# A change to a kernel

A Trainium2 kernel in Tile for eight cores. Each change is traced through the code before it is run; then its result is given, and at the end why.

## The inputs

From the reference program:

~~~python
kernel_name = 'mk_flamingo_gated_d1_seqx_r4_d6f9ee'
~~~

The reference program's inputs, by name, type and shape, before any split over the cores:

~~~text
x: bfloat16 [16, 100, 512]
ctx_512: bfloat16 [16, 361, 128]
g_xattn: bfloat16 [1]
g_ffn: bfloat16 [1]
L0_xattn_Wq: bfloat16 [512, 512]
L0_xattn_Wkv_expand: bfloat16 [1024, 128]
L0_xattn_Wout: bfloat16 [512, 512]
L0_ffn_router_w: bfloat16 [512, 8]
L0_ffn_gate_w: bfloat16 [8, 512, 1024]
L0_ffn_up_w: bfloat16 [8, 512, 1024]
L0_ffn_down_w: bfloat16 [8, 1024, 512]
~~~

## The kernel

This version passes the check below.

~~~python
from contextlib import ExitStack
from concourse import bass, libnrt, mybir
from concourse.kernels.custom_comms.operand import get_peer_info
BF = mybir.dt.bfloat16
F32 = mybir.dt.float32
AF = mybir.ActivationFunctionType
ALU = mybir.AluOpType
AX = mybir.AxisListType
T = 100
H = 512
NH = 16
HD = 32
NE = 8
NI = 1024
C = 128
GROUPS = [list(range(8))]
NEG = -1.0e30
OFF = 200
A = 32
FW = 528
def input_shard_spec():
    all8 = ("core_a", "core_b", "hbm")
    return {
        "x": (all8, None, None),
        "ctx_512": (all8, None, None),
    }
def kernel(tc, ins, outs):
    with ExitStack() as st:
        emit(tc, st, ins, outs[0])
def emit(tc, st, ins, out):
    nc = tc.nc
    cst = st.enter_context(tc.sbuf_pool(name="cst", bufs=1))
    wk = st.enter_context(tc.sbuf_pool(name="wk", bufs=2))
    pp_ = st.enter_context(tc.psum_pool(name="ps", bufs=2))
    BUFS = {"tp": 2, "s": 2, "mm": 2, "pr": 2}
    def ps(shape, dt, tag):
        return pp_.tile(shape, dt, name=tag, tag=tag, bufs=BUFS[tag])
    def sb(shape, dt, name):
        return cst.tile(shape, dt, name=name)
    x, ctx = ins["x"], ins["ctx_512"]
    x_sb = sb([T, 2, H], BF, "x_sb")
    ctx_sb = sb([T, 2, 128], BF, "ctx_sb")
    wq_sb = [sb([128, 2, H], BF, f"wq_sb{i}") for i in range(2)]
    wkv_sb = sb([128, 8, 128], BF, "wkv_sb")
    wo_sb = sb([128, 4, H], BF, "wo_sb")
    rw_sb = sb([128, 4, NE], BF, "rw_sb")
    g_sb = sb([128, 2], BF, "g_sb")
    gw = sb([128, 4, NI], BF, "gw")
    uw = sb([128, 4, NI], BF, "uw")
    dw = sb([128, 8, H], BF, "dw")
    wq_v = ins["L0_xattn_Wq"][:, :].rearrange("(o p) f -> p o f", p=128)
    wkv_v = ins["L0_xattn_Wkv_expand"][:, :].rearrange("(h p o) f -> h p o f", h=2, p=128)
    nc.sync.dma_start(out=x_sb[:, 0, :], in_=x[0])
    nc.sync.dma_start(out=wkv_sb[:, 0:4], in_=wkv_v[0])
    nc.sync.dma_start(out=ctx_sb[:], in_=ctx[:, 0:T, :].rearrange("b p f -> p b f"))
    nc.sync.dma_start(out=wq_sb[0][:], in_=wq_v[:, 0:2])
    nc.sync.dma_start(out=x_sb[:, 1, :], in_=x[1])
    nc.sync.dma_start(out=wq_sb[1][:], in_=wq_v[:, 2:4])
    nc.sync.dma_start(out=wkv_sb[:, 4:8], in_=wkv_v[1])
    nc.sync.dma_start(out=rw_sb[:], in_=ins["L0_ffn_router_w"][:, :].rearrange("(o p) f -> p o f", p=128))
    nc.sync.dma_start(out=wo_sb[:], in_=ins["L0_xattn_Wout"][:, :].rearrange("(o p) f -> p o f", p=128))
    nc.sync.dma_start(out=g_sb[:, 0:1], in_=ins["g_xattn"][:].unsqueeze(0).broadcast_to([128, 1]))
    nc.sync.dma_start(out=g_sb[:, 1:2], in_=ins["g_ffn"][:].unsqueeze(0).broadcast_to([128, 1]))
    pid = nc.sync.partition_id()
    nc.sync.dma_start(out=gw[:], in_=ins["L0_ffn_gate_w"][bass.ds(pid, 1)].rearrange("e (o p) f -> p (e o) f", p=128))
    nc.sync.dma_start(out=uw[:], in_=ins["L0_ffn_up_w"][bass.ds(pid, 1)].rearrange("e (o p) f -> p (e o) f", p=128))
    nc.sync.dma_start(out=dw[:], in_=ins["L0_ffn_down_w"][bass.ds(pid, 1)].rearrange("e (o p) f -> p (e o) f", p=128))
    idn = sb([128, 128], BF, "idn")
    zw = sb([128, 256], BF, "zw")
    warm = sb([128, 1], F32, "warm")
    mask1 = sb([T, 4, T], BF, "mask1")
    k_bd = [sb([128, 4, 4, T], BF, f"k_bd{b}") for b in range(2)]
    xT = [sb([128, 4, T], BF, f"xT{b}") for b in range(2)]
    w2 = sb([128, 4, NE], BF, "w2")
    selB = sb([104, 4, T], BF, "selB")
    ltri = sb([128, 128], BF, "ltri")
    ones = sb([128, 128], BF, "ones")
    v_aug = sb([T, 2, NH, HD + 1], BF, "v_aug")
    mhalf = sb([T, 2], F32, "mhalf")
    rhsB = [[sb([104, T], BF, f"rhsB{b}{m}") for m in range(4)] for b in range(2)]
    pT = [sb([T, NH, 128], BF, f"pT{b}") for b in range(2)]
    iotaL = sb([T, 2, 8, 16], BF, "iotaL")
    iotaC = sb([128, C], BF, "iotaC")
    rank8 = sb([T, NE], F32, "rank8")
    tg = sb([128, 2], F32, "tg")
    xn = sb([T, 2, H], BF, "xn")
    xnT = sb([128, 4, 2, T], BF, "xnT")
    wqT = sb([128, 4, H], BF, "wqT")
    woT = sb([128, 4, H], BF, "woT")
    wkvT = sb([128, 8, 128], BF, "wkvT")
    ctxT = sb([128, 2, T], BF, "ctxT")
    qT = [sb([128, 4, T], BF, f"qT{b}") for b in range(2)]
    rwc = sb([128, 4, NE], BF, "rwc")
    x2 = sb([T, 2, H], F32, "x2")
    xn2 = sb([T, 2, H], BF, "xn2")
    oh = sb([T, 2, NE], BF, "oh")
    pg = sb([T, 2], F32, "pg")
    tx = [sb([128, 2, FW], BF, f"tx{b}") for b in range(2)]
    rx = [sb([128, 2, FW], BF, f"rx{b}") for b in range(2)]
    ty = [[sb([128, 2, 256], BF, f"ty{b}{u}") for u in range(2)] for b in range(2)]
    ry = [[sb([128, 2, 256], BF, f"ry{b}{u}") for u in range(2)] for b in range(2)]
    HALVES = [slice(0, T // 2), slice(T // 2, T)]
    PIECES = [[(u, slice(0, T)) for u in range(2)], [(u, r) for u in range(2) for r in HALVES]]
    fin = [[sb([T, 8, 256], BF, f"fin{b}{k}") for k in range(len(PIECES[b]))] for b in range(2)]
    selT = [sb([128, 2, T], BF, f"selT{b}") for b in range(2)]
    COMPUTE = (mybir.EngineType.PE, mybir.EngineType.Activation, mybir.EngineType.DVE, mybir.EngineType.Pool)
    st.enter_context(tc.manual_schedule(engines=set(COMPUTE)))
    def copy(eng, out, in_):
        if eng == "a":
            nc.scalar.copy(out, in_)
        elif eng == "v":
            nc.vector.tensor_copy(out, in_)
        else:
            nc.gpsimd.tensor_copy(out, in_)
    def dummies(t, n, cols=128):
        for _ in range(n):
            nc.tensor.matmul(t, lhsT=zw[:, 0:t.shape[0]], rhs=zw[:, 0:cols], start=True, stop=True, skip_group_check=True)
    def fill(n, tag):
        dummies(ps([128, 128], F32, tag)[:], n)
    def step(g, n=1):
        for _ in range(n):
            next(g)
    def run(*gens):
        gens = list(gens)
        while gens:
            for g in list(gens):
                if next(g, g) is g:
                    gens.remove(g)
    nc.gpsimd.memset(mask1[:], 0.0)
    nc.vector.memset(zw[:], 0.0)
    nc.vector.memset(idn[:], 0.0)
    nc.vector.memset(selB[:], 0.0)
    nc.vector.memset(k_bd[0][:], 0.0)
    nc.vector.memset(mhalf[:], -0.5)
    nc.vector.memset(ones[:], 1.0)
    nc.scalar.activation(warm[:], zw[:, 0:1], AF.Exp)
    nc.scalar.copy(k_bd[1][:].rearrange("p m j t -> p (m j t)"), zw[:, 0:1].broadcast_to([128, 16 * T]))
    nc.gpsimd.affine_select(out=idn[:], in_=idn[:], pattern=[[-1, 128]], compare_op=ALU.not_equal, fill=1.0, base=0, channel_multiplier=1)
    nc.gpsimd.affine_select(out=mask1[:], in_=mask1[:], pattern=[[0, 4], [-1, T]], compare_op=ALU.is_ge, fill=NEG, base=0, channel_multiplier=1)
    nc.gpsimd.affine_select(out=selB[:], in_=selB[:], pattern=[[0, 4], [-1, T]], compare_op=ALU.not_equal, fill=1.0, base=-4, channel_multiplier=1)
    nc.gpsimd.affine_select(out=selB[0:4], in_=selB[0:4], pattern=[[-1, 4], [0, T]], compare_op=ALU.not_equal, fill=1.0, base=0, channel_multiplier=1)
    def mask_rows(b, m):
        nc.gpsimd.memset(rhsB[b][m][:], 0.0)
        nc.gpsimd.affine_select(out=rhsB[b][m][:], in_=rhsB[b][m][:], pattern=[[1, T]], compare_op=ALU.is_ge, fill=NEG, base=4, channel_multiplier=-1)
    fill(18, "pr")
    nmr = [sb([T, 1], F32, f"nmr{b}") for b in range(2)]
    rs = [sb([T, 1], F32, f"rs{b}") for b in range(2)]
    mv = [sb([T, 2], F32, f"mv{b}") for b in range(2)]
    def stats(b, src):
        s_ = wk.tile([T, 6], F32, name="stats")
        nc.vector.bn_stats(s_[:], src)
        yield
        nc.vector.bn_aggr(mv[b][:], s_[:])
        yield
        nc.vector.tensor_scalar(rs[b][:], mv[b][:, 1:2], 1e-5, None, ALU.add)
        nc.gpsimd.tensor_tensor(rs[b][:], rs[b][:], mhalf[:, 0:1], ALU.pow)
        yield
    def norm_in(b, eng=nc.vector):
        eng.tensor_scalar(xn[:, b, :], x_sb[:, b, :], mv[b][:, 0:1], rs[b][:], ALU.subtract, ALU.mult)
    def norm_in_T(b, eng):
        tp = ps([128, 4, T], BF, "mm")
        for k in range(4):
            nc.tensor.transpose(tp[:, k, :], xn[:, b, k * 128:(k + 1) * 128], idn[0:T, 0:T])
        copy(eng, xnT[:, :, b, :], tp[:])
    def wT_steps(dst, src, o, eng, tag="tp"):
        tp = ps([128, 4, 128], BF, tag)
        for k in range(4):
            nc.tensor.transpose(tp[:, k, :], src[:, k * 128:(k + 1) * 128], idn[:])
        yield
        copy(eng, dst[:, :, o * 128:(o + 1) * 128], tp[:])
        yield
    def wT_group(*args):
        run(wT_steps(*args))
    def q_proj(b, plan):
        m = 0
        for size, eng in plan:
            pq = ps([128, size, T], F32, "mm")
            for i in range(size):
                for k in range(4):
                    nc.tensor.matmul(pq[:, i, :], lhsT=wqT[:, k, (m + i) * 128:(m + i + 1) * 128], rhs=xnT[:, k, b, :], start=(k == 0), stop=(k == 3))
            yield
            if eng == "a":
                nc.scalar.mul(qT[b][:, m:m + size], pq[:], HD ** -0.5)
            else:
                nc.vector.tensor_scalar(qT[b][:, m:m + size], pq[:], HD ** -0.5, None, ALU.mult)
            m += size
            yield
    def wkv_T(hf, eng, tag="tp"):
        tp = ps([128, 4, 128], BF, tag)
        for k in range(4):
            nc.tensor.transpose(tp[:, k, :], wkv_sb[:, hf * 4 + k, :], idn[:])
        copy(eng, wkvT[:, hf * 4:hf * 4 + 4].rearrange("l m r -> l (m r)").rearrange("l (p o) -> l o p", o=4), tp[:])
    def ctx_T(eng, tag="tp"):
        tp = ps([128, 2, T], BF, tag)
        for b in range(2):
            nc.tensor.transpose(tp[:, b, :], ctx_sb[:, b, :], idn[0:T, 0:T])
        copy(eng, ctxT[:], tp[:])
    def k_proj(b, m2, engs, tag):
        pk = ps([128, 2, T], F32, tag)
        for i in range(2):
            nc.tensor.matmul(pk[:, i, :], lhsT=wkvT[:, 2 * m2 + i, :], rhs=ctxT[:, b, :], start=True, stop=True)
        yield
        for j in range(4):
            copy(engs[j], k_bd[b][32 * j:32 * j + 32, 2 * m2:2 * m2 + 2, j], pk[32 * j:32 * j + 32])
            yield
    def x_T(b, eng):
        tp = ps([128, 4, T], BF, "tp")
        for k in range(4):
            nc.tensor.transpose(tp[:, k, :], x_sb[:, b, k * 128:(k + 1) * 128], idn[0:T, 0:T])
        copy(eng, xT[b][:], tp[:])
    vp = {}
    def v_mm(b, tag):
        vp[b] = ps([T, H], F32, tag)
        nc.tensor.matmul(vp[b][:], lhsT=ctxT[:, b, :], rhs=wkvT[:, 4:8, :].rearrange("p a b -> p (a b)"), start=True, stop=True)
    def v_copy(b, eng):
        copy(eng, v_aug[:, b, :, 0:HD], vp[b][:].rearrange("p (h d) -> p h d", d=HD))
    def router_constants():
        pm = ps([128, NE], F32, "tp")
        for k in range(4):
            nc.tensor.matmul(pm[:], lhsT=ones[:], rhs=rw_sb[:, k, :], start=(k == 0), stop=(k == 3))
        nc.vector.scalar_tensor_tensor(rwc[:], pm[:].unsqueeze(1).broadcast_to([128, 4, NE]), -1.0 / H, rw_sb[:], ALU.mult, ALU.add)
    def exchange(dst, src, ns, stream, **kw):
        with tc.collective(replica_groups=GROUPS, shared_outs=[dst], sems=1, stream=stream) as cc:
            (recv,) = cc.sems
            inc = cc.remote_dma_broadcast_einops(dst, src, remote_sem=recv, **kw)
            cc.wait_inc(recv, inc, acquire=[dst], expected_ns=ns)
    def to_rank0(b, src):
        with tc.collective(replica_groups=GROUPS, shared_outs=[t[:] for t in fin[b]], sems=len(fin[b]), stream="f") as cc:
            for arm in tc.SwitchCoreId([mybir.EngineType.Pool], n=256):
                me = arm.logical % 8
                first = arm.logical - me
                def physical(rank):
                    p = libnrt.logical_to_physical_core_id(first + rank, arm.node_id_4, trn_type="TRN2")
                    return type(arm.pa).from_phys(p, node_id=arm.node_id_4)
                peer = get_peer_info(arm.pa, physical(0))
                for k, (u, r) in enumerate(PIECES[b]):
                    cc.remote_dma(fin[b][k][r, me, :], src[u][r], remote_sem=cc.sems[k], pid=peer.peer_pid, routing_id=peer.peer_routing_id, dma_engine_mask=peer.peer_dma_mask)
                if me == 0:
                    n = sum(bin(get_peer_info(physical(r), physical(0)).peer_dma_mask).count("1") for r in range(8))
                    for k, (u, r) in enumerate(PIECES[b]):
                        cc.wait_inc(cc.sems[k], n, acquire=[fin[b][k][r]], expected_ns=2500)
    negm = [sb([T, NH], BF, f"negm{b}") for b in range(2)]
    o_sb = [sb([T, NH, HD], BF, f"o_sb{b}") for b in range(2)]
    oT = [sb([128, 4, T], BF, f"oT{b}") for b in range(2)]
    pr = [None, None]
    mx = [sb([T, 8], F32, f"mx{b}") for b in range(2)]
    sel = [sb([T, 2, 8, 16], BF, f"sel{b}") for b in range(2)]
    s1p = {}
    def s1_a(b, m, tag="s"):
        p = s1p[b, m] = ps([T, 4, T], F32, tag)
        nc.tensor.matmul(p[:], lhsT=idn[0:T, 0:T], rhs=mask1[:], start=True, stop=False, skip_group_check=True)
    def s1_b(b, m):
        nc.tensor.matmul(s1p[b, m][:], lhsT=qT[b][:, m, :], rhs=k_bd[b][:, m], start=False, stop=True, skip_group_check=True)
    def s1_mm(b, m, tag="s"):
        s1_a(b, m, tag)
        s1_b(b, m)
    def s1_max(b, m):
        nc.vector.tensor_reduce(negm[b][:, 4 * m:4 * m + 4], s1p[b, m][:], axis=AX.X, op=ALU.max, negate=True)
    def negT(b, m, eng):
        tp = ps([4, T], BF, "tp")
        nc.tensor.transpose(tp[:], negm[b][:, 4 * m:4 * m + 4], idn[0:T, 0:T])
        copy(eng, rhsB[b][m][0:4, :], tp[:])
    s2p = {}
    def s2_a(b, m, tag="pr"):
        p = s2p[b, m] = ps([T, 4, T], F32, tag)
        for j in range(4):
            nc.tensor.matmul(p[:, j, :], lhsT=k_bd[b][:, m, j, :], rhs=qT[b][:, m, :], start=(j == 0), stop=False, skip_group_check=True)
    def s2_b(b, m):
        p = s2p[b, m]
        for j in range(4):
            nc.tensor.matmul(p[:, j, :], lhsT=selB[:, j, :], rhs=rhsB[b][m][:], start=False, stop=(j == 3), skip_group_check=True)
        nc.scalar.activation(pT[b][:, 4 * m:4 * m + 4, 0:T], p[:], AF.Exp)
    po = {}
    def pv_mm(b, hf, tag, warmers=0):
        po[hf] = ps([128, 8, HD + 1], F32, tag)
        dummies(po[hf][:, 0:3, :].rearrange("p a b -> p (a b)"), warmers, 3 * HD + 3)
        for i in range(8):
            h = hf * 8 + i
            nc.tensor.matmul(po[hf][:, i, :], lhsT=pT[b][:, h, :], rhs=v_aug[:, b, h, :], start=True, stop=True)
    def pv_norm(b, hf):
        rc = wk.tile([T, 8, 1], F32, name="rc")
        nc.vector.reciprocal(rc[:], po[hf][0:T, :, HD:HD + 1])
        yield
        nc.vector.tensor_tensor(o_sb[b][:, hf * 8:hf * 8 + 8, :], po[hf][0:T, :, 0:HD], rc[:].broadcast_to([T, 8, HD]), ALU.mult)
        yield
    def o_T(b, hf, eng, tag="tp"):
        tp = ps([128, 2, T], BF, tag)
        of = o_sb[b][:].rearrange("p h d -> p (h d)")
        for k in range(2):
            c = (2 * hf + k) * 128
            nc.tensor.transpose(tp[:, k, :], of[:, c:c + 128], idn[0:T, 0:T])
        dst = oT[b][:, 2 * hf:2 * hf + 2, :]
        if eng == "a":
            nc.scalar.activation(dst, tp[:], AF.Copy, scale=tg[:, 0:1])
        else:
            nc.vector.tensor_scalar(dst, tp[:], tg[:, 0:1], None, ALU.mult)
    def o_res(b, tag, warmers=0):
        pr[b] = ps([T, H], F32, tag)
        dummies(pr[b][:, 0:128], warmers)
        nc.tensor.matmul(pr[b][:], lhsT=idn[0:T, 0:T], rhs=x_sb[:, b, :], start=True, stop=False)
    def o_proj(b, ks=range(4)):
        for k in ks:
            nc.tensor.matmul(pr[b][:], lhsT=oT[b][:, k, :], rhs=woT[:, k, :], start=False, stop=(k == 3))
    def stats2(b):
        yield from stats(b, pr[b][:])
        yield
        nc.vector.tensor_scalar(nmr[b][:], mv[b][:, 0:1], rs[b][:], -1.0, ALU.mult, ALU.mult)
    def router_W2():
        pw = ps([128, 4, NE], F32, "tp")
        for k in range(4):
            for o in range(4):
                nc.tensor.matmul(pw[:, k, :], lhsT=wo_sb[:, o, k * 128:(k + 1) * 128], rhs=rwc[:, o, :], start=(o == 0), stop=(o == 3))
        nc.vector.tensor_copy(w2[:], pw[:])
    lgs = [None, None]
    def router_mm(b, warmers=0):
        lg = ps([T, 128], F32, "tp")
        dummies(lg[:], warmers)
        lg = lgs[b] = lg[:, 0:NE]
        for k in range(4):
            nc.tensor.matmul(lg, lhsT=xT[b][:, k, :], rhs=rwc[:, k, :], start=(k == 0), stop=False)
        for k in range(4):
            nc.tensor.matmul(lg, lhsT=oT[b][:, k, :], rhs=w2[:, k, :], start=False, stop=(k == 3))
    def router(b):
        lg = lgs[b]
        nc.vector.max(mx[b][:], lg)
        yield
        cand = wk.tile([T, NE], F32, name="cand")
        nc.vector.scalar_tensor_tensor(cand[:], lg, mx[b][:, 0:1], rank8[:], ALU.is_equal, ALU.mult)
        yield
        mx2 = wk.tile([T, 8], F32, name="mx2")
        nc.vector.max(mx2[:], cand[:])
        yield
        nc.vector.tensor_scalar(oh[:, b, :], cand[:], mx2[:, 0:1], None, ALU.is_equal)
        yield
    def norm2(b):
        nc.scalar.activation(xn2[:, b, :], x2[:, b, :], AF.Identity, bias=nmr[b][:], scale=rs[b][:])
    def keep_x2(b):
        nc.scalar.copy(x2[:, b, :], pr[b][:])
    def place(b, warmers=0):
        pp = ps([T, 128], F32, "tp")
        dummies(pp[:], warmers)
        nc.tensor.matmul(pp[:, 0:NE], lhsT=ltri[0:T, 0:T], rhs=oh[:, b, :], start=True, stop=True)
        pv = wk.tile([T, NE], F32, name="pv")
        nc.vector.scalar_tensor_tensor(pv[:], oh[:, b, :], -float(OFF), pp[:, 0:NE], ALU.mult, ALU.add)
        yield
        for h in range(2):
            nc.vector.tensor_tensor(sel[b][:, h], iotaL[:, h], pv[:].unsqueeze(2).broadcast_to([T, 8, 16]), ALU.is_equal)
            yield
    def dispatch(b, tags, warmers=0):
        sf = sel[b][:].rearrange("p h e a -> p h (e a)")
        for h in range(2):
            pd = ps([128, H], F32, tags[h])
            if h == 0:
                dummies(pd[:, 0:128], warmers)
            nc.tensor.matmul(pd[:], lhsT=sf[:, h, :], rhs=xn2[:, b, :], start=True, stop=True)
            copy("av"[h], tx[b][:, h, 0:H], pd[:])
        pf = ps([128, 2, 1 + NE], F32, "tp")
        for h in range(2):
            nc.tensor.matmul(pf[:, h, 0:1], lhsT=sf[:, h, :], rhs=ones[0:T, 0:1], start=True, stop=True)
            nc.tensor.matmul(pf[:, h, 1:1 + NE], lhsT=ones[0:T, :], rhs=oh[:, b, :], start=True, stop=True)
        nc.scalar.copy(tx[b][:, :, H:H + 1 + NE], pf[:])
        exchange(rx[b][:], tx[b][:], 2500, "d", rearrange="R (S a) h f -> S (R a) h f")
    def after(b):
        th = wk.tile([T, 1], F32, name="th")
        nc.gpsimd.tensor_scalar(th[:], mx[b][:, 0:1], rs[b][:], 0.5, ALU.mult, ALU.mult)
        nc.scalar.activation(th[:], th[:], AF.Tanh)
        nc.gpsimd.tensor_scalar(th[:], th[:], 0.5, 0.5, ALU.mult, ALU.add)
        nc.gpsimd.tensor_tensor(pg[:, b:b + 1], th[:], tg[0:T, 1:2], ALU.mult)
    def sel_T(b):
        sf = sel[b][:].rearrange("p h e a -> p h (e a)")
        tp = ps([128, 2, T], BF, "tp")
        for h in range(2):
            nc.tensor.transpose(tp[:, h, :], sf[:, h, :], idn[0:T, 0:T])
        nc.vector.tensor_copy(selT[b][:], tp[:])
    sel2 = [sb([128, 2, C], BF, f"selC{b}") for b in range(2)]
    xgT = [sb([128, 4, C], BF, f"xgT{b}") for b in range(2)]
    sT = [sb([128, 2, 128], BF, f"sT{b}") for b in range(2)]
    hT = [sb([128, 8, C], BF, f"hT{b}") for b in range(2)]
    y = [sb([C, H], BF, f"y{b}") for b in range(2)]
    def m_place(b, warmers=0):
        fl = rx[b][:, :, H]
        pp = ps([128, 128], F32, "tp")
        dummies(pp[:], warmers)
        nc.tensor.matmul(pp[:, 0:2], lhsT=ltri[:], rhs=fl, start=True, stop=False, skip_group_check=True)
        nc.tensor.matmul(pp[:, 1:2], lhsT=ones[:], rhs=rx[b][:, 0, H:H + 1], start=False, stop=True, skip_group_check=True)
        pv = wk.tile([128, 2], F32, name="pv2")
        nc.vector.scalar_tensor_tensor(pv[:], fl, -float(OFF), pp[:, 0:2], ALU.mult, ALU.add)
        yield
        for h in range(2):
            nc.vector.tensor_scalar(sel2[b][:, h, :], iotaC[:], pv[:, h:h + 1], None, ALU.is_equal)
            yield
    def m_gather(b, tag, warmers=0):
        for u in range(2):
            xg = ps([128, 2, C], F32, tag)
            if u == 0:
                dummies(xg[:, 0, :], warmers)
            for i in range(2):
                f = 2 * u + i
                for h in range(2):
                    nc.tensor.matmul(xg[:, i, :], lhsT=rx[b][:, h, f * 128:(f + 1) * 128], rhs=sel2[b][:, h, :], start=(h == 0), stop=(h == 1))
            copy("va"[u], xgT[b][:, 2 * u:2 * u + 2], xg[:])
    def m_selT(b):
        tp = ps([128, 2, 128], BF, "tp")
        for h in range(2):
            nc.tensor.transpose(tp[:, h, :], sel2[b][:, h, :], idn[:])
        nc.vector.tensor_copy(sT[b][:], tp[:])
    def m_up(b, q):
        tag = "pr" if q == 0 else "s"
        g_ps = ps([128, 4, C], F32, tag)
        u_ps = ps([128, 4, C], F32, tag)
        sg = wk.tile([128, 4, C], F32, name="sg")
        for (w, p_) in ((gw, g_ps), (uw, u_ps)):
            for i in range(4):
                it = q * 4 + i
                for f in range(4):
                    nc.tensor.matmul(p_[:, i, :], lhsT=w[:, f, it * 128:(it + 1) * 128], rhs=xgT[b][:, f, :], start=(f == 0), stop=(f == 3))
                if w is gw and i == 3:
                    nc.scalar.activation(sg[:], g_ps[:], AF.Silu)
                yield
        nc.vector.tensor_tensor(hT[b][:, q * 4:q * 4 + 4, :], sg[:], u_ps[:], ALU.mult)
        yield
    yp = {}
    def m_down(b, u):
        yp[u] = ps([C, 256], F32, "mm")
        down(b, u, 0)
    def down(b, u, q):
        cols = slice(u * 256, u * 256 + 256)
        for it in range(4 * q, 4 * q + 4):
            nc.tensor.matmul(yp[u][:], lhsT=hT[b][:, it, :], rhs=dw[:, it, cols], start=(it == 0), stop=(it == 7))
        if q == 1:
            copy("aa"[u], y[b][:, cols], yp[u][:])
    def m_return(b, u):
        cols = slice(u * 256, u * 256 + 256)
        if b == 0:
            pe = ps([128, 2, 256], F32, "mm")
            for h in range(2):
                nc.tensor.matmul(pe[:, h, :], lhsT=sT[b][:, h, :], rhs=y[b][:, cols], start=True, stop=True)
            copy("av"[u], ty[b][u][:], pe[:])
            return
        for h in range(2):
            pe = ps([128, 256], F32, "pr" if u == 0 else "s")
            nc.tensor.matmul(pe[:], lhsT=sT[b][:, h, :], rhs=y[b][:, cols], start=True, stop=True)
            copy("va"[h], ty[b][u][:, h, :], pe[:])
    def send_back(b):
        with tc.collective(replica_groups=GROUPS, shared_outs=[ry[b][0][:], ry[b][1][:]], sems=2, stream="r") as cc:
            inc = [cc.remote_dma_broadcast_einops(ry[b][u][:], ty[b][u][:], remote_sem=cc.sems[u], rearrange="R (S a) h f -> S (R a) h f") for u in range(2)]
            for u in range(2):
                cc.wait_inc(cc.sems[u], inc[u], acquire=[ry[b][u][:]], expected_ns=2500)
    over = sb([128, 2], F32, "over")
    flag = sb([1, 1], mybir.dt.int32, "flag")
    viol = [sb([128, NE], BF, f"viol{b}") for b in range(2)]
    def check_slots(b):
        nc.vector.tensor_scalar(viol[b][:], rx[b][:, 0, H + 1:H + 1 + NE], float(A), 4096.0, ALU.is_gt, ALU.mult)
    def check_counts(b):
        pc = ps([128, 2, NE], F32, "tp")
        nc.tensor.matmul(pc[:, 0, :], lhsT=ones[:], rhs=rx[b][:, 0, H + 1:H + 1 + NE], start=True, stop=True)
        nc.tensor.matmul(pc[:, 1, :], lhsT=ones[:], rhs=viol[b][:], start=True, stop=True)
        nc.vector.tensor_reduce(over[:, b:b + 1], pc[:], axis=AX.XY, op=ALU.max)
    def any_over():
        nc.vector.tensor_scalar(flag[:], over[0:1, 0:1], over[0:1, 1:2], 16.0 * C, ALU.max, ALU.is_gt)
    def all_experts():
        acc = sb([T, 2, H], F32, "acc")
        ohf = sb([T, 2, NE], F32, "ohf")
        hf = sb([128, 8, 2 * T], BF, "hf")
        zf = sb([T, 2, 2, 256], BF, "zf")
        nc.vector.tensor_copy(ohf[:], oh[:])
        for b in range(2):
            tp = ps([128, 4, T], BF, "tp")
            for k in range(4):
                nc.tensor.transpose(tp[:, k, :], xn2[:, b, k * 128:(k + 1) * 128], idn[0:T, 0:T])
            nc.vector.tensor_copy(xnT[:, :, b, :], tp[:])
        for e in range(NE):
            for w, name in ((gw, "gate"), (uw, "up"), (dw, "down")):
                nc.gpsimd.dma_start(out=w[:], in_=ins[f"L0_ffn_{name}_w"][e].rearrange("(o p) f -> p o f", p=128))
            for it in range(8):
                g_ps = ps([128, 2 * T], F32, "s")
                u_ps = ps([128, 2 * T], F32, "pr")
                for w, p_ in ((gw, g_ps), (uw, u_ps)):
                    for f in range(4):
                        nc.tensor.matmul(p_[:], lhsT=w[:, f, it * 128:(it + 1) * 128], rhs=xnT[:, f].rearrange("p b t -> p (b t)"), start=(f == 0), stop=(f == 3))
                sg = wk.tile([128, 2 * T], F32, name="sgf")
                nc.scalar.activation(sg[:], g_ps[:], AF.Silu)
                nc.vector.tensor_tensor(hf[:, it, :], sg[:], u_ps[:], ALU.mult)
            for b in range(2):
                y_ps = ps([T, H], F32, "mm")
                for it in range(8):
                    nc.tensor.matmul(y_ps[:], lhsT=hf[:, it, b * T:(b + 1) * T], rhs=dw[:, it, :], start=(it == 0), stop=(it == 7))
                if e == 0:
                    nc.vector.tensor_scalar(acc[:, b, :], y_ps[:], ohf[:, b, e:e + 1], None, ALU.mult)
                else:
                    nc.vector.scalar_tensor_tensor(acc[:, b, :], y_ps[:], ohf[:, b, e:e + 1], acc[:, b, :], ALU.mult, ALU.add)
        for b in range(2):
            for u in range(2):
                cols = slice(u * 256, u * 256 + 256)
                nc.vector.scalar_tensor_tensor(zf[:, b, u, :], acc[:, b, cols], pg[:, b:b + 1], x2[:, b, cols], ALU.mult, ALU.add)
                exchange(fin[0][u][:], zf[:, b, u, :], 4000, "all", repeat="R p f -> S p R f")
            for u in range(2):
                nc.gpsimd.dma_start(out=out[:, :, u * 256:u * 256 + 256].rearrange("(r b) t f -> b t r f", b=2)[b], in_=fin[0][u][:])
    def m_unsort(b, warmers=0):
        z = []
        for u in range(2):
            cols = slice(u * 256, u * 256 + 256)
            pz = ps([T, 256], F32, "mm")
            if u == 0:
                dummies(pz[:, 0:128], warmers)
            for h in range(2):
                nc.tensor.matmul(pz[:], lhsT=selT[b][:, h, :], rhs=ry[b][u][:, h, :], start=(h == 0), stop=(h == 1))
            z.append(wk.tile([T, 256], BF, name=f"z{u}"))
            nc.vector.scalar_tensor_tensor(z[u][:], pz[:], pg[:, b:b + 1], x2[:, b, cols], ALU.mult, ALU.add)
        to_rank0(b, z)
    def store(b):
        for arm in tc.SwitchCoreId([mybir.EngineType.SP], n=256):
            if arm.logical % 8 == 0:
                for k, (u, r) in enumerate(PIECES[b]):
                    nc.sync.dma_start(out=out[:, r, u * 256:u * 256 + 256].rearrange("(r b) t f -> b t r f", b=2)[b], in_=fin[b][k][r])
    x_T(0, "a")
    s0, s1_ = stats(0, x_sb[:, 0, :]), stats(1, x_sb[:, 1, :])
    step(s0, 3)
    for m in range(4):
        mask_rows(0, m)
    wkv_T(0, "a", "pr")
    ctx_T("v", "pr")
    norm_in(0)
    w0_, w1_ = wT_steps(wqT, wq_sb[0][:, 0, :], 0, "v", "tp"), wT_steps(wqT, wq_sb[0][:, 1, :], 1, "v", "tp")
    run(w0_)
    k00, k01 = k_proj(0, 0, "aaaa", "pr"), k_proj(0, 1, "aaaa", "pr")
    next(k00)
    next(k01)
    norm_in_T(0, "v")
    run(w1_)
    run(k00)
    run(k01)
    s1_a(0, 0)
    s1_a(0, 1)
    q0 = q_proj(0, ((1, "v"), (1, "v"), (1, "a"), (1, "a")))
    step(q0)
    w2_, w3_ = wT_steps(wqT, wq_sb[1][:, 0, :], 2, "v", "tp"), wT_steps(wqT, wq_sb[1][:, 1, :], 3, "a", "tp")
    next(w2_)
    next(w3_)
    step(q0)
    run(w2_)
    step(q0)
    run(w3_)
    s1_b(0, 0)
    wkv_T(1, "a", "pr")
    step(q0)
    s1_max(0, 0)
    s1_b(0, 1)
    step(q0)
    s1_max(0, 1)
    step(q0, 2)
    run(q0)
    nc.gpsimd.memset(v_aug[:, :, :, HD:HD + 1], 1.0)
    nc.gpsimd.memset(pT[0][:, :, T:128], 0.0)
    nc.gpsimd.iota(rank8[:], pattern=[[-1, NE]], base=8, channel_multiplier=0, allow_small_or_imprecise_dtypes=True)
    nc.gpsimd.memset(ltri[:], 1.0)
    nc.gpsimd.affine_select(out=ltri[:], in_=ltri[:], pattern=[[1, 128]], compare_op=ALU.is_gt, fill=0.0, base=0, channel_multiplier=-1)
    nc.gpsimd.iota(iotaL[:], pattern=[[16, 2], [0, 8], [1, 16]], base=-OFF, channel_multiplier=0, allow_small_or_imprecise_dtypes=True)
    for b in range(2):
        nc.gpsimd.memset(tx[b][:, :, H:FW], 0.0)
    for m in range(4):
        mask_rows(1, m)
    nc.gpsimd.memset(pT[1][:, :, T:128], 0.0)
    nc.gpsimd.iota(iotaC[:], pattern=[[1, C]], base=-OFF, channel_multiplier=0, allow_small_or_imprecise_dtypes=True)
    s1_mm(0, 2)
    s1_max(0, 2)
    negT(0, 0, "a")
    v_mm(0, "mm")
    s2_a(0, 0)
    v_copy(0, "a")
    s1_mm(0, 3)
    s1_max(0, 3)
    negT(0, 1, "a")
    s2_b(0, 0)
    negT(0, 2, "a")
    s2_a(0, 1)
    s2_b(0, 1)
    negT(0, 3, "a")
    s2_a(0, 2)
    s2_b(0, 2)
    router_constants()
    step(s1_, 3)
    norm_in(1, nc.gpsimd)
    s2_a(0, 3)
    pv_mm(0, 0, "s")
    s2_b(0, 3)
    nc.scalar.activation(tg[:], g_sb[:], AF.Tanh)
    run(pv_norm(0, 0))
    wT_group(woT, wo_sb[:, 0, :], 0, "v", "mm")
    wT_group(woT, wo_sb[:, 1, :], 1, "a", "mm")
    pv_mm(0, 1, "s")
    o_T(0, 0, "v")
    wT_group(woT, wo_sb[:, 2, :], 2, "a", "mm")
    run(pv_norm(0, 1))
    wT_group(woT, wo_sb[:, 3, :], 3, "a", "mm")
    router_W2()
    o_res(0, "pr")
    k10, k11 = k_proj(1, 0, "aaaa", "s"), k_proj(1, 1, "vvvv", "s")
    o_T(0, 1, "v", "mm")
    next(k10)
    next(k11)
    run(k10)
    run(k11)
    o_proj(0)
    router_mm(0)
    st, ro = stats2(0), router(0)
    norm_in_T(1, "a")
    next(st)
    next(ro)
    keep_x2(0)
    step(st, 2)
    run(ro)
    run(st)
    q1 = q_proj(1, ((2, "a"), (2, "a")))
    pl = place(0)
    next(pl)
    step(q1)
    norm2(0)
    step(q1)
    run(pl)
    step(q1)
    dispatch(0, ("mm", "mm"), 2)
    run(q1)
    s1_mm(1, 0, "s")
    s1_max(1, 0)
    s1_mm(1, 1, "s")
    s1_max(1, 1)
    s2_a(1, 0)
    negT(1, 0, "a")
    v_mm(1, "mm")
    v_copy(1, "a")
    s1_mm(1, 2, "s")
    s1_max(1, 2)
    negT(1, 1, "a")
    s2_b(1, 0)
    s1_mm(1, 3, "s")
    s1_max(1, 3)
    negT(1, 2, "a")
    s2_a(1, 1)
    s2_b(1, 1)
    negT(1, 3, "a")
    s2_a(1, 2)
    s2_b(1, 2)
    pv_mm(1, 0, "s")
    s2_a(1, 3)
    s2_b(1, 3)
    run(pv_norm(1, 0))
    nc.scalar.activation(warm[0:T, :], x_sb[:, 0, 0:1], AF.Silu)
    x_T(1, "v")
    pv_mm(1, 1, "s")
    o_T(1, 0, "v")
    run(pv_norm(1, 1))
    run(m_place(0))
    o_res(1, "s")
    m_gather(0, "mm")
    o_T(1, 1, "v")
    m0 = m_up(0, 0)
    step(m0, 1)
    o_proj(1)
    router_mm(1)
    st, ro = stats2(1), router(1)
    next(st)
    next(ro)
    step(m0, 3)
    keep_x2(1)
    step(st, 2)
    run(ro)
    step(m0, 2)
    pl = place(1)
    next(pl)
    run(st)
    norm2(1)
    run(pl)
    run(m0)
    check_slots(0)
    m1 = m_up(0, 1)
    step(m1, 2)
    dispatch(1, ("mm", "mm"))
    run(m1)
    after(0)
    after(1)
    m_selT(0)
    m_down(0, 0)
    sel_T(0)
    m_down(0, 1)
    sel_T(1)
    down(0, 0, 1)
    run(m_place(1))
    down(0, 1, 1)
    m_gather(1, "s")
    m_return(0, 0)
    m_return(0, 1)
    send_back(0)
    m0 = m_up(1, 0)
    step(m0, 4)
    check_slots(1)
    check_counts(0)
    m_selT(1)
    step(m0, 2)
    check_counts(1)
    m_unsort(0)
    store(0)
    run(m0)
    any_over()
    run(m_up(1, 1))
    m_down(1, 0)
    m_down(1, 1)
    down(1, 0, 1)
    down(1, 1, 1)
    m_return(1, 0)
    m_return(1, 1)
    send_back(1)
    m_unsort(1, 12)
    store(1)
    rv = nc.values_load(flag[0:1, 0:1], engines=COMPUTE, min_val=0, max_val=1, skip_runtime_bounds_check_because="0 or 1 by construction")
    with tc.If(rv > 0, preferred_fallthrough_block=False):
        all_experts()
~~~

## The check

Each version is built for the chip and then run in the instruction-level simulator with its race detector on. The run must end, and the outputs must be finite and agree with the reference within bounds. A version can fail by a data race, a semaphore race, a deadlock, NaN or inf, wrong values, a read of memory that it has not written, or a refusal by the build. The simulator fills memory that was never written with NaN and refuses most reads of bytes that still belong to an earlier tile. Tile gives a tile its slot at its first write; tiles of one tag take their slots in the order in which the code first writes them, while other ready work may be reordered; a deadlock over slots is found when the kernel is built.

## Change 1, to the kernel above

~~~diff
--- before.py
+++ after.py
@@ -239,6 +239,8 @@
                     n = sum(bin(get_peer_info(physical(r), physical(0)).peer_dma_mask).count("1") for r in range(8))
                     for k, (u, r) in enumerate(PIECES[b]):
                         cc.wait_inc(cc.sems[k], n, acquire=[fin[b][k][r]], expected_ns=2500)
+    pq = sb([T, 8, T], BF, "pq")
+    negq = sb([T, 8], F32, "negq")
     negm = [sb([T, NH], BF, f"negm{b}") for b in range(2)]
     o_sb = [sb([T, NH, HD], BF, f"o_sb{b}") for b in range(2)]
     oT = [sb([128, 4, T], BF, f"oT{b}") for b in range(2)]
@@ -255,7 +257,17 @@
         s1_a(b, m, tag)
         s1_b(b, m)
     def s1_max(b, m):
-        nc.vector.tensor_reduce(negm[b][:, 4 * m:4 * m + 4], s1p[b, m][:], axis=AX.X, op=ALU.max, negate=True)
+        dst = negq[:, 4 * m:4 * m + 4] if QROWS[b][m] else negm[b][:, 4 * m:4 * m + 4]
+        nc.vector.tensor_reduce(dst, s1p[b, m][:], axis=AX.X, op=ALU.max, negate=True)
+    QROWS = [(True, True, False, False), (False, False, False, False)]
+    def exps(b, m):
+        for h in range(4 * m, 4 * m + 4):
+            nc.scalar.activation(pq[:, h, :], s1p[b, m][:, h - 4 * m, :], AF.Exp, bias=negq[:, h:h + 1])
+    def p_T(b, m, eng="v"):
+        tp = ps([T, 4, T], BF, "tp")
+        for j in range(4):
+            nc.tensor.transpose(tp[:, j, :], pq[:, 4 * m + j, :], idn[0:T, 0:T])
+        copy(eng, pT[b][:, 4 * m:4 * m + 4, 0:T], tp[:])
     def negT(b, m, eng):
         tp = ps([4, T], BF, "tp")
         nc.tensor.transpose(tp[:], negm[b][:, 4 * m:4 * m + 4], idn[0:T, 0:T])
@@ -516,7 +528,7 @@
     x_T(0, "a")
     s0, s1_ = stats(0, x_sb[:, 0, :]), stats(1, x_sb[:, 1, :])
     step(s0, 3)
-    for m in range(4):
+    for m in range(2, 4):
         mask_rows(0, m)
     wkv_T(0, "a", "pr")
     ctx_T("v", "pr")
@@ -530,19 +542,20 @@
     run(w1_)
     run(k00)
     run(k01)
-    s1_a(0, 0)
-    s1_a(0, 1)
+    s1_a(0, 0, "s")
+    s1_a(0, 1, "s")
     q0 = q_proj(0, ((1, "v"), (1, "v"), (1, "a"), (1, "a")))
     step(q0)
     w2_, w3_ = wT_steps(wqT, wq_sb[1][:, 0, :], 2, "v", "tp"), wT_steps(wqT, wq_sb[1][:, 1, :], 3, "a", "tp")
     next(w2_)
     next(w3_)
+    s1_a(0, 2, "pr")
     step(q0)
     run(w2_)
     step(q0)
     run(w3_)
     s1_b(0, 0)
-    wkv_T(1, "a", "pr")
+    wkv_T(1, "a", "tp")
     step(q0)
     s1_max(0, 0)
     s1_b(0, 1)
@@ -562,64 +575,65 @@
         mask_rows(1, m)
     nc.gpsimd.memset(pT[1][:, :, T:128], 0.0)
     nc.gpsimd.iota(iotaC[:], pattern=[[1, C]], base=-OFF, channel_multiplier=0, allow_small_or_imprecise_dtypes=True)
-    s1_mm(0, 2)
+    exps(0, 0)
+    s1_b(0, 2)
     s1_max(0, 2)
-    negT(0, 0, "a")
+    s1_a(0, 3, "pr")
+    s1_b(0, 3)
+    s1_max(0, 3)
+    exps(0, 1)
     v_mm(0, "mm")
-    s2_a(0, 0)
-    v_copy(0, "a")
-    s1_mm(0, 3)
-    s1_max(0, 3)
-    negT(0, 1, "a")
-    s2_b(0, 0)
-    negT(0, 2, "a")
-    s2_a(0, 1)
-    s2_b(0, 1)
-    negT(0, 3, "a")
-    s2_a(0, 2)
+    negT(0, 2, "v")
+    s2_a(0, 2, "mm")
+    negT(0, 3, "v")
     s2_b(0, 2)
+    p_T(0, 0)
+    s2_a(0, 3, "mm")
+    s2_b(0, 3)
+    p_T(0, 1)
+    v_copy(0, "v")
     router_constants()
+    nc.scalar.activation(tg[:], g_sb[:], AF.Tanh)
+    wo0, wo1, wo2, wo3 = [wT_steps(woT, wo_sb[:, o, :], o, "aaaa"[o], "pr") for o in range(4)]
+    next(wo0)
+    next(wo1)
+    pv_mm(0, 0, "s")
+    run(wo0)
+    run(wo1)
+    pv_mm(0, 1, "s")
+    run(pv_norm(0, 0))
+    next(wo2)
+    next(wo3)
+    run(pv_norm(0, 1))
+    o_T(0, 0, "v", "mm")
+    run(wo2)
+    run(wo3)
+    router_W2()
+    o_T(0, 1, "v", "mm")
     step(s1_, 3)
-    norm_in(1, nc.gpsimd)
-    s2_a(0, 3)
-    pv_mm(0, 0, "s")
-    s2_b(0, 3)
-    nc.scalar.activation(tg[:], g_sb[:], AF.Tanh)
-    run(pv_norm(0, 0))
-    wT_group(woT, wo_sb[:, 0, :], 0, "v", "mm")
-    wT_group(woT, wo_sb[:, 1, :], 1, "a", "mm")
-    pv_mm(0, 1, "s")
-    o_T(0, 0, "v")
-    wT_group(woT, wo_sb[:, 2, :], 2, "a", "mm")
-    run(pv_norm(0, 1))
-    wT_group(woT, wo_sb[:, 3, :], 3, "a", "mm")
-    router_W2()
+    k10, k11 = k_proj(1, 0, "aaaa", "s"), k_proj(1, 1, "vvvv", "s")
     o_res(0, "pr")
-    k10, k11 = k_proj(1, 0, "aaaa", "s"), k_proj(1, 1, "vvvv", "s")
-    o_T(0, 1, "v", "mm")
     next(k10)
     next(k11)
+    o_proj(0)
     run(k10)
-    run(k11)
-    o_proj(0)
     router_mm(0)
     st, ro = stats2(0), router(0)
-    norm_in_T(1, "a")
     next(st)
     next(ro)
     keep_x2(0)
     step(st, 2)
     run(ro)
+    norm_in(1, nc.gpsimd)
     run(st)
-    q1 = q_proj(1, ((2, "a"), (2, "a")))
     pl = place(0)
     next(pl)
-    step(q1)
     norm2(0)
-    step(q1)
     run(pl)
-    step(q1)
-    dispatch(0, ("mm", "mm"), 2)
+    dispatch(0, ("pr", "mm"), 2)
+    run(k11)
+    norm_in_T(1, "a")
+    q1 = q_proj(1, ((2, "a"), (2, "a")))
     run(q1)
     s1_mm(1, 0, "s")
     s1_max(1, 0)
@@ -641,31 +655,32 @@
     negT(1, 3, "a")
     s2_a(1, 2)
     s2_b(1, 2)
-    pv_mm(1, 0, "s")
+    run(m_place(0))
+    m_gather(0, "mm")
     s2_a(1, 3)
     s2_b(1, 3)
+    pv_mm(1, 0, "s")
+    nc.scalar.activation(warm[0:T, :], x_sb[:, 0, 0:1], AF.Silu)
     run(pv_norm(1, 0))
-    nc.scalar.activation(warm[0:T, :], x_sb[:, 0, 0:1], AF.Silu)
     x_T(1, "v")
     pv_mm(1, 1, "s")
-    o_T(1, 0, "v")
     run(pv_norm(1, 1))
-    run(m_place(0))
-    o_res(1, "s")
-    m_gather(0, "mm")
-    o_T(1, 1, "v")
     m0 = m_up(0, 0)
     step(m0, 1)
+    o_T(1, 0, "v")
+    step(m0, 1)
+    o_T(1, 1, "v")
+    step(m0, 1)
+    o_res(1, "s")
     o_proj(1)
     router_mm(1)
     st, ro = stats2(1), router(1)
     next(st)
     next(ro)
-    step(m0, 3)
     keep_x2(1)
     step(st, 2)
     run(ro)
-    step(m0, 2)
+    step(m0, 3)
     pl = place(1)
     next(pl)
     run(st)
~~~

### Trace

1. The hunks in order:
 - New SBUF tiles `pq` [T,8,T] BF (1600 B per partition) and `negq` [T,8] F32 (32 B).
 - `s1_max` picks `negq` or `negm` by `QROWS`. `exps` (ScalarE, PSUM to `pq`) and `p_T` (TensorE transpose in tag "tp", copy to `pT`) are new.
 - `mask_rows(0, m)` now runs for m = 2, 3 only.
 - `s1_a(0,2)` moves up into tag "pr". `wkv_T(1)` moves from "pr" to "tp".
 - Batch 0 attention is rewritten: heads 0–7 use `exps`/`p_T`, and heads 8–15 use `s2_a(...,"mm")`. `v_copy(0)` moves late and to VectorE. The `woT` groups move to "pr". The k11, norm_in(1) and q1 work moves after `dispatch(0, ("pr","mm"), 2)`.
 - Batch 1: `m_place(0)` and `m_gather(0)` move earlier, the steps of `m0` are redistributed, and `o_res(1,"s")` comes later.

2. Names. Does the outer `pq` collide with `pq = ps(...)` in `q_proj`? That one is local to the generator, so no. `QROWS` is bound after `s1_max` is defined but before any call. `QROWS[0]` is True for m = 0, 1, so `negq[:, 0:4]` and `[:, 4:8]` are written; `exps` reads h = 0..7 only. Heads 8–15 and all of batch 1 still use `negm`.

3. Is the new softmax path the same quantity? `s1_b` uses lhsT `qT[:, m]` and rhs `k_bd[:, m]`, giving [query, j, key] on top of `mask1`, which holds NEG where key exceeds query. `exps` computes exp(s + negq) with negq = -max, so masked entries become exp(about -1e30) = 0. `p_T` transposes each [100 query, 100 key] block to [key, query] and writes `pT[0][:, 4m:4m+4, 0:T]`, the layout that `s2_b` writes. For m=1, j=3, `pq[:, 7]` goes to `pT[:, 7]`. The values agree.

4. Operands. `exps` reads PSUM on ScalarE with a [T,1] F32 SBUF bias and writes SBUF bf16, which is legal. The transpose output is BF in a BF PSUM tile of 800 B, inside one bank; its runs are even (100 elements), as the Trainium skill's PSUM page asks for element-wise placement. The copy is on VectorE.

5. Is anything read that lost its writer? `rhsB[0][0]` and `rhsB[0][1]` are no longer filled, and `negm[0][:, 0:8]` is unwritten. Their readers were `s2_b(0,0)`, `s2_b(0,1)`, `negT(0,0)` and `negT(0,1)`, and all four are removed. `pT[0][:, :, T:128]` still gets the GpSimd memset before `pv_mm`. The ones column of `v_aug` is still set; `v_copy(0,"v")` precedes `pv_mm(0,0)`.

6. Slots through the first section. "pr": fill, wkv_T(0), ctx_T, k00, k01; both k tiles are copied by `run(k00)` and `run(k01)`. Then `s1_a(0,2,"pr")` takes one and `s1_a(0,3,"pr")` the other. "tp": w2_ and w3_ are both open and are copied by `run(w2_)` and `run(w3_)` before `wkv_T(1,"a","tp")`. "s": s1p[0,0] and s1p[0,1] stay until `exps(0,0)` and `exps(0,1)`.

7. Accumulation of s1p[0,2]: `s1_a` opens with start=True and `s1_b(0,2)` comes much later with start=False. Could a different group clear its bits meanwhile? The zero region is one bank by the Trainium skill's PSUM page, and no other tile shares the bank while this one lives. The bits survive. `qT[0]` m = 2 and 3 are copied by `step(q0, 2)` and `run(q0)` beforehand.

8. Tag "mm" in the rewrite: `v_mm(0)` takes slot X, `s2_a(0,2,"mm")` slot Y, then `s2_a(0,3,"mm")` wants a slot while vp[0] is unread. `v_copy(0,"v")` follows `p_T(0,1)`, whose transposes follow `s2_a(0,3)` on TensorE. Under strict rotation this would be a cycle. Are slots rotated, or taken from whatever is free? In the passing kernel, `step(q1)` a third time opens q1's second mm tile, then `dispatch(0, ("mm","mm"), 2)` writes two more mm tiles, and only `run(q1)` reads the q1 tile. Rotation would put the second pd on that q1 slot, whose ScalarE read lies behind the pf copy, which lies behind pd on TensorE: a cycle in a kernel that passes. So a freed slot is reused. Here Y is freed by the Exp in `s2_b(0,2)`, issued before `s2_a(0,3)`. That Exp needs `s2_a(0,2)`, `negT(0,2)`, the `negT(0,3)` transpose ahead of `s2_b(0,2)` on TensorE, and ScalarE's earlier `exps`; none of these waits for `v_copy(0,"v")`. The suspected cycle opens at that Exp.

9. Engine order around it. VectorE: negT copies, p_T(0,0) copy, p_T(0,1) copy, v_copy. ScalarE: exps(0,0), exps(0,1), Exp(0,2), Exp(0,3), Tanh. TensorE: negT 2, s2_a 2, negT 3, s2_b 2, p_T 0, s2_a 3, s2_b 3, p_T 1. Each item waits only on items earlier in this text. "tp" tiles are each copied before the second one after.

10. woT part: `next(wo0)` and `next(wo1)` fill both "pr" slots, as s1p[0,2] and s1p[0,3] ended at their `s1_max`. `run(wo0)` and `run(wo1)` free them before wo2 and wo3. The "s" slots hold po[0] and po[1], freed by `pv_norm` before `next(k10)` and `next(k11)`. `o_res(0,"pr")` follows `run(wo3)`. `o_proj(0)` has all of `woT` and `oT[0]`, and `tg` precedes `o_T`.

11. dispatch(0): pr[0] holds one "pr" slot until `keep_x2(0)`, which is earlier, so pd0 fits; pd1 in "mm" fits because both `o_T` tiles are copied. `run(k11)` then frees "s" before `s1_mm(1,0)`. `norm_in(1)` on GpSimd follows `step(s1_, 3)`, so `rs[1]` is written; `stats2(1)` overwrites it only later. `norm_in_T(1)` follows it and precedes q1. `run(st)` completes nmr before `norm2(0)`.

12. Batch 1: `m_place(0)` waits on the receive of rx[0], whose send in `dispatch(0)` is ahead on every core, so no core waits on a later send. `m_gather(0,"mm")` finds vp[1] already copied. m_up(0,0) writes "pr" after s2_b(1,3) has read its tile. Steps are 1+1+1+3, then `run(m0)`, eight matmul groups and the product in all. `o_res(1,"s")` follows both `pv_norm(1,*)`. x_T(1) precedes `router_mm(1)`. m1's g and u in "s" follow `keep_x2(1)`.

13. Races: bank sharing between the VectorE `tensor_reduce` and ScalarE `exps` on one s1p tile is ordered by the `negq` dependence as well as by the tile tracking. The remote streams and semaphores are untouched. SBUF grows by about 1.6 KiB.

14. Forecast: the riskiest place is the late `v_copy(0,"v")` holding an "mm" slot across `s2_a(0,3,"mm")`; the Exp in `s2_b(0,2)` frees the other slot. No fault remains, so the version is expected to pass.

Verdict before the run: it passes the check (chance of passing: 84 in 100).

### Result

The version passed the check.

## Why change 1 passed

A near version read memory that it had not written, or went out of bounds:

~~~text
concourse.bass_interp.WorkerFailure: Worker process crashed during simulation: 1 (exit code 1), 2 (exit code 1), 3 (exit code 1), 4 (exit code 1), 5 (exit code 1), 6 (exit code 1), 7 (exit code 1), 8 (exit code 1)
Worker 1 raised RuntimeError: Attempt to read data for sbuf tensor tg_157 (id: 42) accessed memory that's uninitialized
(The other workers' errors are in this exception's `raised`, and on stderr.)
~~~

From that version to this one:

~~~diff
--- before.py
+++ after.py
@@ -594,4 +594,5 @@
     v_copy(0, "v")
     router_constants()
+    nc.scalar.activation(tg[:], g_sb[:], AF.Tanh)
     wo0, wo1, wo2, wo3 = [wT_steps(woT, wo_sb[:, o, :], o, "aaaa"[o], "pr") for o in range(4)]
     next(wo0)
@@ -606,5 +607,4 @@
     run(pv_norm(0, 1))
     o_T(0, 0, "v", "mm")
-    nc.scalar.activation(tg[:], g_sb[:], AF.Tanh)
     run(wo2)
     run(wo3)
~~~

The most fragile point is `tg`, which `o_T` reads as the per-partition scale of `oT`: `nc.vector.tensor_scalar(dst, tp[:], tg[:, 0:1], None, ALU.mult)`. Its only writer is `nc.scalar.activation(tg[:], g_sb[:], AF.Tanh)`. The rewrite moves both the Tanh and the first `o_T(0, 0, ...)`. Tile derives dependences from accesses in the order in which the code makes them, so a reader written before its writer gets no wait on that write.

The near version has the Tanh after `o_T(0, 0, "v", "mm")`. There VectorE reads `tg` with no earlier write, and the simulator names exactly that tile: `sbuf tensor tg_157` "accessed memory that's uninitialized". The message does not name the reading instruction; `o_T(0, 0, ...)` is the likely one, being the only use of `tg` before the Tanh there.

In this version the Tanh stands straight after `router_constants()`, before the `wo0` to `wo3` generators and before both `o_T(0, ...)` calls, so the write precedes every read and Tile orders ScalarE's write before VectorE's read. The later readers, `o_T(1, ...)` and `after`, come further on. The rule comes from the code and the message.

On a chip. No chip run of this version is shown, and a pass in the simulator leaves that open.

The trace in hindsight. The forecast was right. The deciding check is in step 10, "`tg` precedes `o_T`"; it is stated in a clause, without quoting the Tanh line, while step 14 ranks the late `v_copy(0,"v")` in "mm" as the riskiest place.

One clause of step 1 is false: `norm_in(1, nc.gpsimd)` does not move after `dispatch(0, ("pr", "mm"), 2)`. It stands between `run(ro)` and `run(st)`, ahead of that call, and `next(k11)` also stays ahead of it; only `run(k11)`, `norm_in_T(1, "a")` and q1 follow. The verdict does not rest on that clause, since step 11 needs only that `norm_in(1)` follows `step(s1_, 3)` and precedes `norm_in_T(1)`.

Step 8 rests on an inference from the passing kernel's q1 and dispatch order that a freed slot is reused; the pass settles that this build has no slot cycle at `s2_a(0,3,"mm")`. The pass also settles the doubts about the dropped `rhsB[0][0]` and `rhsB[0][1]`, the split accumulation of s1p[0,2] and the early `m_gather(0)` in the simulator.

To carry over. When a rewrite moves a small one-time setup write such as the Tanh into `tg`, check that it still stands in the code ahead of the first moved reader; Tile orders a read only after writes already made.
